# Two transformer layers with YAT and decayed attention, MoE and MLP

A Trainium2 kernel in raw Bass, and a series of changes to it. Each change is traced through the code, then its result is given.

The kernel runs phases A to E, of which layer B (YAT attention) and layer D (softmax attention with a decay factor) walk 128 heads in slots through `each_slot`: two unrolled filling turns, a `Fori` loop of eight heads per trip, and closing slots. In each attention slot the PE writes scores to PSUM banks 0 to 3, transposes probabilities through banks 4 and 5, accumulates values in bank 6 and turns a finished group of four heads in bank 7. ACT and DVE form the probabilities in the four-deep `Y`, evacuate the transposes into `PT`, and the DVE copies the group result to `pvs` and writes `oall`. Engines run their own instruction streams and are ordered only by semaphores such as `scores`, `quot`, `probs`, `turned`, `evac0`, `evac1`, `pv`, `pvs`, `pvT` and `out`. Several start at a nonzero count given by memsets, and layer D continues layer B's counts through `At`.

## The inputs

The reference program's inputs, by name, type and shape:

~~~text
L0_attn_inputs_q: float32 [8, 512, 128]
L0_attn_wq: float32 [128, 128]
L0_attn_bq: float32 [128]
L0_attn_aq: float32 [1]
L0_attn_wk: float32 [128, 128]
L0_attn_bk: float32 [128]
L0_attn_ak: float32 [1]
L0_attn_wv: float32 [128, 128]
L0_attn_bv: float32 [128]
L0_attn_av: float32 [1]
L0_attn_wo: float32 [128, 128]
L0_attn_bo: float32 [128]
L0_ffn_gate_w: float32 [8, 128]
L0_ffn_gate_b: float32 [8]
L0_ffn_rms_w: float32 [8]
L0_ffn_w1: float32 [8, 128, 256]
L0_ffn_b1: float32 [8, 256]
L0_ffn_w2: float32 [8, 256, 128]
L0_ffn_b2: float32 [8, 128]
L0_c: float32 [8, 128]
L0_wmod: float32 [128, 768]
L1_attn_W_q: float32 [128, 128]
L1_attn_W_k: float32 [128, 128]
L1_attn_W_v: float32 [128, 128]
L1_attn_W_o: float32 [128, 128]
L1_attn_W_down_kv: float32 [128, 32]
L1_attn_W_up_k: float32 [32, 128]
L1_attn_W_up_v: float32 [32, 128]
L1_ffn_W1: float32 [512, 128]
L1_ffn_b1: float32 [512]
L1_ffn_W2: float32 [128, 512]
L1_ffn_b2: float32 [128]
L1_ffn_scale: float32 []
L1_c: float32 [8, 128]
L1_wmod: float32 [128, 768]
~~~

## The kernel

This version passes the check below. Parts that the changes do not touch are left out, as marked.

~~~python
import math
from itertools import zip_longest
from contextlib import ExitStack
import numpy as np
import concourse.bass as bass
from concourse import mybir
F32 = mybir.dt.float32
BF16 = mybir.dt.bfloat16
U32 = mybir.dt.uint32
ALU = mybir.AluOpType
ACT = mybir.ActivationFunctionType
AX_X = mybir.AxisListType.X
B, S, D = 8, 512, 128
H, DH = 16, 8
P = 128
NT = S // P
GH = 4
NG = H // GH
GROUPS = B * NG
HEADS = B * H
SPLITS = 3
KROWS = SPLITS * SPLITS * DH
VC = DH + 1
EX, HID = 8, 256
EU = EX * HID // P
MH = 512
MU = MH // P
LN_EPS = 1e-5
ATT_EPS = 1e-5
RMS_EPS = float(np.finfo(np.float32).eps)
NORM_EPS = 1e-6
YAT_BASE = math.sqrt(D) / math.log(1 + D)
DOT_SCALE = 1 / math.sqrt(D)
ZERO_GUARD = 1e-12
SA, CA, GA, SB, CB, GB = range(6)
LAYER = {"B": 0, "D": 1}
LAG = {"B": 3, "D": 2}
UNROLL = 8
OUT_LAG = 6
FILL = 2
PAIR = 2
TURNS = B // PAIR
class Order:
    def __init__(self, eng, sem, base):
        self.eng, self.sem, self.base, self.n = eng, sem, base, 0
    def __call__(self, ins):
        self.n += 1
        ins.then_inc(self.sem, 1)
        self.eng.wait_ge(self.sem, self.base + self.n)
OWN = {"dveA": 34, "dveC": 38, "dveE": 16, "actA": 2, "actC": 3, "actE": 1}
def own_base(eng, ph, i):
    before = sum(OWN[eng + q] * TURNS for q in "ACE"[:"ACE".index(ph)])
    return i * OWN[eng + ph] + before
SCORES0 = 2 * GH * 2 - 7
TURNED0 = 13
QUOT0 = 3
PV0 = 2
DOWN0 = 4
STACK = 2 * SPLITS * SPLITS * 16
class At:
    def __init__(self, turn, L):
        self.place = turn * 2
        self.turn = turn + LAYER[L] * (HEADS // UNROLL)
        self.group, self.head = self.turn * 2, self.turn * UNROLL
def build(nc, xT, cT, wmod, wqkv, bqkv, alpha, wo0, bo0, gwT, gb, rms, w1, b1, w2, b2,
          l1w, l1down, l1up, l1wo, mw1, mb1, mw2, mb2, scale, ident_in, blk_in, decay_in,
          parts, x1, out):
    ctx = ExitStack()
    with ctx:
        def sb(name, shape, dt=F32):
            return ctx.enter_context(nc.sbuf_tensor(name, shape, dt))
        sems = {}
        def sem(name):
            if name not in sems:
                sems[name] = ctx.enter_context(nc.semaphore(name))
            return sems[name]
        vall = sb("vall", [P, GROUPS, NT, GH, VC])
        vg = sb("vg", [P, 2, NT, GH, 32])
        oall = sb("oall", [P, GROUPS, NT, GH * DH])
        qst = sb("qst", [P, 2, GH, S], BF16)
        kst = sb("kst", [P, 2, GH, S], BF16)
        decay = sb("decay", [P, NT, S])
        big = sb("big", [P, 56 * S])
        small = sb("small", [P, 64])
        mod = sb("mod", [P, B, 12])
        mbs = sb("mbs", [P, PAIR, 12])
        ident = sb("ident", [P, P])
        mean_w = sb("mean_w", [P, P])
        ones = sb("ones", [P, P])
        blk = sb("blk", [P, P])
        wmod_sb = big[:, 46 * S:49 * S].rearrange("p (l m) -> p l m", l=2)
        c_sb = sb("c_sb", [P, 2, B])
        sil = sb("sil", [P, 4, 2, B])
        w_qkv = sb("w_qkv", [P, 3, D])
        b_qkv = sb("b_qkv", [P, 3])
        al = sb("al", [P, 3])
        s_base = sb("s_base", [P, 3])
        s_yat = sb("s_yat", [P, 3])
        wn = sb("wn", [P, 3])
        wo0_sb = sb("wo0_sb", [P, D])
        bo0_sb = sb("bo0_sb", [P, 1])
        gw_sb = sb("gw_sb", [P, EX])
        gb_sb = sb("gb_sb", [P, EX])
        rms_sb = sb("rms_sb", [P, EX])
        w1_sb = big[:, 46 * S:50 * S].rearrange("p (u c) -> p u c", u=EU)
        b1_sb = sb("b1_sb", [P, EU])
        w2_sb = big[:, 50 * S:54 * S].rearrange("p (u c) -> p u c", u=EU)
        b2_sb = sb("b2_sb", [P, EX])
        b2s = sb("b2s", [P, 1])
        l1w_sb = sb("l1w_sb", [P, 3, D])
        dn_sb = sb("dn_sb", [P, 32])
        up_sb = sb("up_sb", [32, 2, D])
        wo1_sb = sb("wo1_sb", [P, D])
        mw1_sb = sb("mw1_sb", [P, MH])
        mb1_sb = sb("mb1_sb", [P, MU])
        mw2_sb = sb("mw2_sb", [P, MU, D])
        mb2_sb = sb("mb2_sb", [P, 1])
        sc_sb = sb("sc_sb", [P, 1])
        ps = ctx.enter_context(nc.psum_tensor("ps", [P, 8, 512], F32))
        HS = NT * S
        Y = [big[:, n * HS:(n + 1) * HS] for n in range(4)]
        A = [big[:, (4 + n) * HS:(5 + n) * HS] for n in range(2)]
        PT = [big[:, (6 + 4 * n) * HS:(10 + 4 * n) * HS].rearrange("p (j t s) -> p j t s", j=GH, t=NT)
# ... lines 124 to 130 left out
                def at(*slots):
                    for n in slots:
                        yield big[:, (23 * p + n) * S:(23 * p + n + 1) * S]
# ... lines 134 to 143 left out
            def bank(self, n):
                return ps[:, 4 * self.p + n, :]
            def sem(self, ph, name):
                return sem(f"{ph}{self.p}_{name}")
# ... lines 148 to 152 left out
        nb = sb("nb", [P, 4, NT])
        rec = sb("rec", [P, 2, NT * GH])
        def bank(n):
            return ps[:, n, :]
        block = ctx.enter_context(nc.Block())
        def wait_apart(eng, s, value):
            if not isinstance(value, int):
                value = eng.to_reg(value)
            eng.wait_ge(sem("loaded"), LOADED)
            eng.wait_ge(s, value)
        def in_turns(*steps):
            for _ in zip_longest(*steps):
                pass
        def norm_mean(w):
            nc.tensor.matmul(w.bank(0), mean_w[:, :], w.xb, start=True, stop=True)\
              .then_inc(w.sem("N", "mean"), 1)
        def norm_var(pe, w, n):
            pe.wait_ge(w.sem("N", "sq"), n + 1)
            nc.tensor.matmul(w.bank(1), mean_w[:, :], w.sq, start=True, stop=True)\
              .then_inc(w.sem("N", "var"), 1)
        def norm_pe(pe, w, n):
            pe.wait_ge(w.sem("N", "x"), n + (1 - TURNS))
            norm_mean(w)
            yield
            norm_var(pe, w, n)
            yield
        def norm_act(act, own, w, n):
            act.wait_ge(w.sem("N", "xc"), n + 1)
            nc.scalar.activation(w.sq, w.xc, ACT.Square).then_inc(w.sem("N", "sq"), 1)
            yield
            act.wait_ge(w.sem("N", "v"), n + 1)
            own(nc.scalar.activation(w.r, w.v, ACT.Ln))
            nc.scalar.activation(w.r, w.r, ACT.Exp, scale=-0.5).then_inc(w.sem("N", "r"), 1)
            yield
        def newton(own, v, r, t):
            own(nc.vector.tensor_tensor(t, r, r, ALU.mult))
            own(nc.vector.tensor_tensor(t, t, v, ALU.mult))
            own(nc.vector.tensor_scalar(t, t, -0.5, 1.5, ALU.mult, ALU.add))
            own(nc.vector.tensor_tensor(r, r, t, ALU.mult))
# ... lines 192 to 200 left out
            own(nc.vector.tensor_tensor(w.h, w.xc, w.r, ALU.mult))
            nc.vector.tensor_scalar(w.h, w.h, w.mb[:, gain:gain + 1], w.mb[:, shift:shift + 1],
                                    ALU.mult, ALU.add).then_inc(w.sem("N", "h"), 1)
            yield
        def split(own, w, src, dst, done):
            own(nc.vector.tensor_copy(dst[:, 0, :], src))
            own(nc.vector.tensor_tensor(w.rest, src, dst[:, 0, :], ALU.subtract))
            own(nc.vector.tensor_copy(dst[:, 1, :], w.rest))
            own(nc.vector.tensor_tensor(w.rest, w.rest, dst[:, 1, :], ALU.subtract))
            nc.vector.tensor_copy(dst[:, 2, :], w.rest).then_inc(done, 1)
        def store_parts(sp, ph, layer, w, i, o):
            sp.wait_ge(w.sem(ph, ("pq", "pk")[o]), i + 1 + o)
            for a in range(SPLITS):
                dst = parts[layer, o, bass.ds(i * PAIR + w.p, 1), :, a, :, :].rearrange("o h d t -> (o h) d t")
                sp.dma_start(dst, (w.pq, w.pk)[o][:, a, :]).then_inc(w.sem(ph, "stored"), 16)
        def parts_stored(eng, ph):
            for w in work:
                eng.wait_ge(w.sem(ph, "stored"), 16 + TURNS * 2 * SPLITS * 16)
        def load_x(sp, ph, src, w, i, done):
            wait_apart(sp, done, i + 1)
            sp.dma_start(w.xb, src[:, bass.ts(i * PAIR + w.p, S)]).then_inc(w.sem("N", "load"), 16)
        def values_to_groups(own, w, i, n):
            by = w.bank(n).rearrange("p (t g j d) -> p g t j d", t=NT, g=NG, j=GH)
            for g in range(NG):
                own(nc.vector.tensor_copy(vall[:, bass.ds(i * (PAIR * NG) + (w.p * NG + g), 1), :, :, 0:DH]
                                          .rearrange("p o t j d -> p (o t) j d"), by[:, g]))
        def batch_in_pool(pool, ph, w, i, done, with_out):
            wait_apart(pool, done, i + 1)
            nc.gpsimd.tensor_copy(w.mb, mod[:, bass.ds(i * PAIR + w.p, 1), :].rearrange("p o m -> p (o m)"))\
              .then_inc(w.sem("N", "mb"), 1)
            if with_out:
                for g in range(NG):
                    nc.gpsimd.tensor_copy(
                        w.os.rearrange("p (t g c) -> p t g c", t=NT, g=NG)[:, :, g, :],
                        oall[:, bass.ds(i * (PAIR * NG) + (w.p * NG + g), 1), :, :].rearrange("p o t c -> p (o t) c"))\
                      .then_inc(w.sem(ph, "os"), 1)
        def attn_out_pe(pe, ph, w, i, n, wo):
            pe.wait_ge(w.sem(ph, "os"), i * NG + NG)
            for t in range(NT):
                last = nc.tensor.transpose(w.bank(0)[:, t * P:(t + 1) * P], w.os[:, t * P:(t + 1) * P],
                                           ident[:, :])
            last.then_inc(w.sem("O", "oT"), 1)
            yield
            pe.wait_ge(w.sem("O", "oTs"), n + 1)
            nc.tensor.matmul(w.bank(1), wo[:, :], w.oT, start=True, stop=True)\
              .then_inc(w.sem("O", "ao"), 1)
            yield
        def attn_out_dve(dve, own, ph, w, i, n, bias, gate):
            dve.wait_ge(w.sem("O", "oT"), n + 1)
            nc.vector.tensor_copy(w.oT, w.bank(0)).then_inc(w.sem("O", "oTs"), 1)
            yield
            dve.wait_ge(w.sem("N", "mb"), i + (TURNS * "ACE".index(ph) + 1))
            dve.wait_ge(w.sem("N", "load"), i * 16 + (TURNS * "ACE".index(ph) + 1) * 16)
            dve.wait_ge(w.sem("O", "ao"), n + 1)
            own(nc.vector.tensor_scalar(w.ao, w.bank(1), bias, w.mb[:, gate:gate + 1], ALU.add, ALU.mult))
            nc.vector.tensor_tensor(w.xb, w.xb, w.ao, ALU.add).then_inc(w.sem("N", "x"), 1)
            yield
        def mlp_pe(pe, ph, w, i, n, up, down):
            def rise(u):
                if u >= 2:
                    pe.wait_ge(w.sem(ph, "gelu"), i * n + (u - 1))
                nc.tensor.matmul(w.bank(u % 2), up(u), w.h, start=True, stop=True)\
                  .then_inc(w.sem(ph, "up"), 1)
            rise(0)
            rise(1)
            yield
            for u in range(n):
                if u + 2 < n:
                    rise(u + 2)
                pe.wait_ge(w.sem(ph, "gelu"), i * n + (u + 1))
                nc.tensor.matmul(w.bank(2), down(u), w.g[u % 4], start=(u == 0), stop=(u == n - 1))\
                  .then_inc(w.sem(ph, "down"), 1)
                yield
        def mlp_act(act, ph, w, i, n, bias):
            for u in range(n):
                act.wait_ge(w.sem(ph, "down"), i * n + (u + 1))
                act.wait_ge(w.sem(ph, "up"), i * n + (u + 1))
                nc.scalar.activation(w.g[u % 4], w.bank(u % 2), ACT.Gelu, bias=bias[:, u:u + 1])\
                  .then_inc(w.sem(ph, "gelu"), 1)
                yield
        def each_slot(eng, L, slot):
            for turn in range(FILL):
                for s in range(UNROLL):
                    slot(s, At(turn, L), lambda n, turn=turn: turn * UNROLL + n >= 0)
            with eng.Fori(FILL, HEADS // UNROLL) as i:
                at = At(i, L)
                for s in range(UNROLL):
                    slot(s, at, lambda n: True)
            end = At(HEADS // UNROLL, L)
            for s in range(LAG[L] + OUT_LAG):
                slot(s, end, lambda n: n < 0)
        def attn_sp(sp, L):
            src_of = [parts[LAYER[L], o].rearrange("b (g j) a d t -> (b g) j a d t", g=NG) for o in range(2)]
            with sp.Fori(0, GROUPS // 2) as i:
                for g in range(2):
                    sp.wait_ge(sem("scores"), At(i, L).head * 2 + (8 * g + 1))
                    for a in range(SPLITS):
                        for r in range(SPLITS):
                            row = (a * SPLITS + r) * DH
                            for o, st, part in ((0, qst, r), (1, kst, a)):
                                src = src_of[o][bass.ds(i * 2 + g, 1), :, part, :, :]
                                sp.dma_start(st[row:row + DH, g, :, :], src.rearrange("o j d t -> d (o j) t"))\
                                  .then_inc(sem(f"stack{g}"), 16)
        def attn_pool(pool, L):
            with pool.Fori(0, GROUPS // 2) as i:
                for g in range(2):
                    wait_apart(pool, sem("pv"), At(i, L).group + (g + 1))
                    nc.gpsimd.tensor_copy(
                        vg[:, g, :, :, 0:VC],
                        vall[:, bass.ds(i * 2 + g, 1), :, :, :].rearrange("p o t j c -> p (o t) j c"))\
                      .then_inc(sem("vg"), 1)
        def attn_pe(pe, L, wait_read):
            def scores(n, at):
                par = (n // GH) % 2
                if n % GH == 0:
                    pe.wait_ge(sem(f"stack{par}"), at.turn * STACK + STACK)
                for c in range(2):
                    wait_read(n, c, at)
                    for t in (2 * c, 2 * c + 1):
                        last = nc.tensor.matmul(bank(t), qst[:, par, n % GH, t * P:(t + 1) * P],
                                                kst[:, par, n % GH, :], start=True, stop=True)
                    last.then_inc(sem("scores"), 1)
            def transposes(n, at):
                pe.wait_ge(sem("probs"), at.head + (n + 1))
                for kt in range(NT):
                    pe.wait_ge(sem(f"evac{kt % 2}"), at.head * 2 + (2 * n + kt // 2 + 1))
                    for t in range(NT):
                        last = nc.tensor.transpose(ps[:, 4 + kt % 2, t * P:(t + 1) * P],
                                                   Y[n % 4][:, t * S + kt * P:t * S + (kt + 1) * P], ident[:, :])
                    last.then_inc(sem("turned"), 1)
            def values(n, kt, at):
                g, par = n // GH, (n // GH) % 2
                if kt == 0:
                    for k in range(2):
                        pe.wait_ge(sem(f"evac{k}"), at.head * 2 + (8 * g + 9))
                    pe.wait_ge(sem("vg"), at.group + (g + 1))
                    pe.wait_ge(sem("pvs"), at.group + (g + 1))
                for j in range(GH):
                    last = nc.tensor.matmul(ps[32 * j:32 * j + 32, 6, :], vg[:, par, kt, j, :], PT[par][:, j, kt, :],
                                            start=(kt == 0), stop=(kt == NT - 1))
                if kt == NT - 1:
                    last.then_inc(sem("pv"), 1)
            def by_token(n, at):
                g, par = n // GH, (n // GH) % 2
                pe.wait_ge(sem("pvs"), at.group + (g + 2))
                pe.wait_ge(sem("out"), at.group + (g + 1))
                for t in range(NT):
                    last = nc.tensor.transpose(ps[:, 7, t * P:(t + 1) * P], pvs[:, par, t * P:(t + 1) * P],
                                               ident[:, :])
                last.then_inc(sem("pvT"), 1)
            def slot(s, at, on):
                if on(s):
                    scores(s, at)
                n = s - LAG[L]
                if on(n):
                    transposes(n, at)
                if n % GH == 0 and on(n - 2 * GH):
                    by_token(n - 2 * GH, at)
                if on(n - GH):
                    values(n - GH, n % GH, at)
            each_slot(pe, L, slot)
        def group_out_dve(dve, L, n, at, on):
            m = n - n % GH - 2 * GH
            g, par = m // GH, (m // GH) % 2
            if n % GH == 0 and on(m):
                dve.wait_ge(sem("pv"), at.group + (g + 1 + PV0))
                nc.vector.tensor_copy(pvs[:, par, :], bank(6)).then_inc(sem("pvs"), 1)
            if n % GH == 1 and on(m):
                dve.wait_ge(sem("pvT"), at.group + (g + 1))
                by = bank(7).rearrange("p (m c) -> p m c", c=32)
                nc.vector.reciprocal(rec[:, par, :], by[:, :, DH]).then_inc(sem("rec"), 1)
                dve.wait_ge(sem("rec"), at.group + (g + 1))
                dst = oall[:, bass.ds(at.place + g, 1), :, :].rearrange("p o t (j d) -> p (o t j) d", d=DH)
                nc.vector.tensor_tensor(dst, by[:, :, 0:DH],
                                        rec[:, par, :].unsqueeze(2).broadcast_to([P, NT * GH, DH]), ALU.mult)\
                  .then_inc(sem("out"), 1)
        def attn1_act(act):
            def slot(s, at, on):
                if on(s):
                    act.wait_ge(sem("turned"), at.head * 4 + (4 * s + 1))
                    for c in range(2):
                        act.wait_ge(sem("scores"), at.head * 2 + (2 * s + c + 1 + SCORES0))
                        nc.scalar.activation(Y[s % 4][:, c * 2 * S:(c + 1) * 2 * S],
                                             ps[:, 2 * c:2 * c + 2, :].rearrange("p a s -> p (a s)"),
                                             ACT.Square).then_inc(sem("scored"), 1)
                n = s - 1
                if on(n):
                    act.wait_ge(sem("abs"), at.head + (n + 1))
                    nc.scalar.activation(A[n % 2], A[n % 2], ACT.Ln).then_inc(sem("ln"), 1)
                    act.wait_ge(sem("ln"), at.head + (n + 1))
                    nc.scalar.activation(A[n % 2], A[n % 2], ACT.Exp, scale=-2.0).then_inc(sem("inv"), 1)
                n = s - 2
                if on(n):
                    act.wait_ge(sem("bias"), at.head + (n + 1))
                    for t in range(NT):
                        sl = Y[n % 4][:, t * S:(t + 1) * S]
                        last = nc.scalar.activation(sl, sl, ACT.Exp, bias=nb[:, n % 4, t:t + 1], scale=0.5)
                    last.then_inc(sem("probs"), 1)
            each_slot(act, "B", slot)
        def attn1_dve(dve):
            def evac(n, kt, at):
                dve.wait_ge(sem("turned"), at.head * 4 + (4 * n + kt + 1 + TURNED0))
                nc.vector.tensor_copy(PT[(n // GH) % 2][:, n % GH, kt, :], bank(4 + kt % 2))\
                  .then_inc(sem(f"evac{kt % 2}"), 1)
            def slot(s, at, on):
                if on(s):
                    dve.wait_ge(sem("scored"), at.head * 2 + (2 * s + 4))
                    nc.vector.tensor_scalar(Y[s % 4], Y[s % 4], 1.0, ZERO_GUARD, ALU.subtract, ALU.subtract)\
                      .then_inc(sem("den"), 1)
                    dve.wait_ge(sem("den"), at.head + (s + 1))
                    nc.vector.tensor_scalar(A[s % 2].bitcast(U32), Y[s % 4].bitcast(U32), 0x7fffffff, None,
                                            ALU.bitwise_and).then_inc(sem("abs"), 1)
                n, m = s - 1, s - 3
                group_out_dve(dve, "B", m, at, on)
                if on(m):
                    evac(m, 0, at)
                    evac(m, 1, at)
                for t in range(NT):
                    if on(n):
                        if t == 0:
                            wait_apart(dve, sem("inv"), at.head + (n + 1))
                        sl = slice(t * S, (t + 1) * S)
                        nc.vector.tensor_tensor_reduce(out=Y[n % 4][:, sl], in0=Y[n % 4][:, sl], in1=A[n % 2][:, sl],
                                                       scale=-1.0, scalar=-3e38, op0=ALU.mult, op1=ALU.max,
                                                       accum_out=mx[:, n % 4, t:t + 1]).then_inc(sem("quot"), 1)
                    if on(m) and t in (1, 2):
                        evac(m, t + 1, at)
                if on(n):
                    dve.wait_ge(sem("quot"), at.head * 4 + (4 * n + 4 + QUOT0))
                    nc.vector.tensor_scalar(nb[:, n % 4, :], mx[:, n % 4, :], -0.5, None, ALU.mult)\
                      .then_inc(sem("bias"), 1)
            each_slot(dve, "B", slot)
        def attn2_act(act):
            def slot(s, at, on):
                for t in range(NT):
                    n = s - 1
                    if on(n):
                        if t == 0:
                            act.wait_ge(sem("bias"), at.head + (n + 1))
                        sl = Y[n % 4][:, t * S:(t + 1) * S]
                        ins = nc.scalar.activation(sl, sl, ACT.Exp, bias=nb[:, n % 4, t:t + 1], scale=DOT_SCALE)
                        if t == NT - 1:
                            ins.then_inc(sem("probs"), 1)
                    n = s - 2
                    if on(n) and t % 2:
                        act.wait_ge(sem("turned"), at.head * 4 + (4 * n + t + 1 + TURNED0))
                        nc.scalar.activation(PT[(n // GH) % 2][:, n % GH, t, :], bank(5), ACT.Copy)\
                          .then_inc(sem("evac1"), 1)
            each_slot(act, "D", slot)
        def attn2_dve(dve):
            def slot(s, at, on):
                for t in range(NT):
                    if on(s):
                        if t == 0:
                            dve.wait_ge(sem("turned"), at.head * 4 + (4 * s + 1))
                        wait_apart(dve, sem("scores"), at.head * 2 + (2 * s + t // 2 + 1 + SCORES0))
                        nc.vector.tensor_tensor_reduce(out=Y[s % 4][:, t * S:(t + 1) * S], in0=bank(t),
                                                       in1=decay[:, t, :],
                                                       scale=1.0, scalar=-3e38, op0=ALU.mult, op1=ALU.max,
                                                       accum_out=mx[:, s % 4, t:t + 1]).then_inc(sem("quot"), 1)
                    n = s - 2
                    if on(n) and t % 2 == 0:
                        dve.wait_ge(sem("turned"), at.head * 4 + (4 * n + t + 1 + TURNED0))
                        nc.vector.tensor_copy(PT[(n // GH) % 2][:, n % GH, t, :], bank(4)).then_inc(sem("evac0"), 1)
                if on(s):
                    dve.wait_ge(sem("quot"), at.head * 4 + (4 * s + 4 + QUOT0))
                    nc.vector.tensor_scalar(nb[:, s % 4, :], mx[:, s % 4, :], -DOT_SCALE, None, ALU.mult)\
                      .then_inc(sem("bias"), 1)
                group_out_dve(dve, "D", s - 2, at, on)
            each_slot(dve, "D", slot)
        loads = [(c_sb[:, :, :], cT), (wmod_sb[:, :, :], wmod), (mean_w[:, :], blk_in[:, 0, :]),
                 (ident[:, :], ident_in), (blk[:, :], blk_in[:, 1, :]), (ones[:, :], blk_in[:, 2, :]),
                 (w_qkv[:, :, :], wqkv), (b_qkv[:, :], bqkv), (al[:, :], alpha.partition_broadcast(P)),
                 (decay[:, :, :], decay_in), (wo0_sb[:, :], wo0), (bo0_sb[:, :], bo0), (gw_sb[:, :], gwT),
                 (gb_sb[:, :], gb.partition_broadcast(P)), (rms_sb[:, :], rms.partition_broadcast(P)),
                 (b1_sb[:, :], b1), (b2_sb[:, :], b2),
                 (l1w_sb[:, :, :], l1w), (dn_sb[:, :], l1down), (up_sb[:, :, :], l1up), (wo1_sb[:, :], l1wo),
                 (mw1_sb[:, :], mw1), (mb1_sb[:, :], mb1), (mw2_sb[:, :, :], mw2), (mb2_sb[:, :], mb2),
                 (sc_sb[:, :], scale.partition_broadcast(P))]
        LOADED = 16 * len(loads)
        @block.sync
        def _(sp):
            for dst, src in loads:
                sp.dma_start(dst, src).then_inc(sem("loaded"), 16)
            sp.wait_ge(sem("modps"), 1)
            with sp.Fori(0, TURNS) as i:
                for w in work:
                    load_x(sp, "A", xT, w, i, w.sem("A", "pk"))
                for o in range(2):
                    for w in work:
                        store_parts(sp, "A", 0, w, i, o)
            parts_stored(sp, "A")
            sp.wait_ge(sem("zeros"), 4)
            attn_sp(sp, "B")
            sp.wait_ge(sem("out"), GROUPS + 1)
            sp.dma_start(w1_sb, w1).then_inc(sem("experts"), 16)
            sp.dma_start(w2_sb, w2).then_inc(sem("experts"), 16)
            with sp.Fori(0, TURNS) as i:
                for w in work:
                    wait_apart(sp, w.sem("C", "xst"), i * 16 + 16)
                    load_x(sp, "C", xT, w, i, w.sem("C", "pk"))
                for w in work:
                    sp.wait_ge(w.sem("N", "x"), i * 2 + 2)
                    sp.dma_start(x1[:, bass.ts(i * PAIR + w.p, S)], w.xb).then_inc(w.sem("C", "xst"), 16)
                for o in range(2):
                    for w in work:
                        store_parts(sp, "C", 1, w, i, o)
            parts_stored(sp, "C")
            for w in work:
                sp.wait_ge(w.sem("C", "xst"), 16 + 16 * TURNS)
            attn_sp(sp, "D")
            sp.wait_ge(sem("out"), 2 * GROUPS + 1)
            with sp.Fori(0, TURNS) as i:
                for w in work:
                    load_x(sp, "E", x1, w, i, w.sem("E", "res"))
                for w in work:
                    sp.wait_ge(w.sem("E", "res"), i + 2)
                    sp.dma_start(out[:, bass.ts(i * PAIR + w.p, S)], w.res).then_inc(w.sem("E", "outd"), 16)
            for w in work:
                sp.wait_ge(w.sem("E", "outd"), 16 + 16 * TURNS)
        @block.gpsimd
        def _(pool):
            first = [("scored", 2), ("quot", QUOT0), ("turned", TURNED0), ("scores", SCORES0), ("pv", PV0),
                     ("pvs", 1), ("out", 1), ("evac0", 1), ("evac1", 1)]
            for p in range(PAIR):
                first += [(f"A{p}_pk", 1), (f"C{p}_pk", 1), (f"E{p}_res", 1), (f"A{p}_stored", 16),
                          (f"C{p}_stored", 16), (f"C{p}_xst", 16), (f"E{p}_outd", 16),
                          (f"C{p}_down", DOWN0), (f"E{p}_down", DOWN0)]
            for n, (name, count) in enumerate(first):
                nc.gpsimd.memset(small[:, n:n + 1], 0.0).then_inc(sem(name), count)
            nc.gpsimd.memset(s_base[:, :], YAT_BASE).then_inc(sem("base"), 1)
            nc.gpsimd.memset(vg[:, :, :, :, :], 0.0).then_inc(sem("zeros"), 1)
            nc.gpsimd.memset(vall[:, :, :, :, DH:VC], 1.0).then_inc(sem("zeros"), 1)
            pool.wait_ge(sem("loaded"), LOADED)
            pool.wait_ge(sem("base"), 1)
            nc.gpsimd.tensor_tensor(s_yat[:, :], s_base[:, :], al[:, :], ALU.pow).then_inc(sem("yat"), 1)
            pool.wait_ge(sem("mod"), 1)
            with pool.Fori(0, TURNS) as i:
                for w in work:
                    batch_in_pool(pool, "A", w, i, w.sem("A", "pk"), False)
            for w in work:
                pool.wait_ge(w.sem("A", "pk"), TURNS + 1)
            pool.wait_ge(sem("zeros"), 4)
            attn_pool(pool, "B")
# ... lines 545 to 555 left out
        def first_guess(act, own, ready, v, r, done, i):
            act.wait_ge(ready, i + 1)
            own(nc.scalar.activation(r, v, ACT.Ln))
            nc.scalar.activation(r, r, ACT.Exp, scale=-0.5).then_inc(done, 1)
# ... lines 560 to 575 left out
        def c_act(act, w, i):
            own = Order(act, w.sem("N", "act"), own_base("act", "C", i))
            yield from norm_act(act, own, w, i * 2 + TURNS)
            first_guess(act, own, w.sem("C", "ms"), w.tiny[:, 0:4], w.tiny[:, 4:8], w.sem("C", "rms"), i)
            yield
            act.wait_ge(w.sem("C", "lm"), i + 1)
            nc.scalar.activation(w.t[:, 32:64], w.t[:, 0:32], ACT.Exp, scale=2.0).then_inc(w.sem("C", "le"), 1)
            yield
            yield from mlp_act(act, "C", w, i, EU, b1_sb)
            yield from norm_act(act, own, w, i * 2 + (TURNS + 1))
            assert own.n == OWN["actC"]
        def e_act(act, w, i):
            own = Order(act, w.sem("N", "act"), own_base("act", "E", i))
            yield from norm_act(act, own, w, i + 3 * TURNS)
            yield from mlp_act(act, "E", w, i, MU, mb1_sb)
            assert own.n == OWN["actE"]
# ... lines 592 to 678 left out
        def _(pe):
# ... lines 680 to 693 left out
            pe.wait_ge(sem("zeros"), 4)
            attn_pe(pe, "B", lambda n, c, at: pe.wait_ge(sem("scored"), at.head * 2 + (2 * n + c + 1)))
            with pe.Fori(0, TURNS) as i:
                in_turns(*(c_pe(pe, w, i) for w in work))
            attn_pe(pe, "D", lambda n, c, at: pe.wait_ge(sem("quot"), at.head * 4 + (4 * n + 2 * c + 1)))
            with pe.Fori(0, TURNS) as i:
                in_turns(*(e_pe(pe, w, i) for w in work))
# ... lines 701 to 731 left out
        def c_dve(dve, w, i):
# ... lines 733 to 738 left out
            by_expert = lambda v: v[:, :].unsqueeze(1).broadcast_to([P, NT, EX])
            by_token = lambda c: tiny[:, c:c + NT].unsqueeze(2).broadcast_to([P, NT, EX])
            dve.wait_ge(w.sem("C", "lg"), i + 1)
            own(nc.vector.tensor_tensor(lg, w.bank(2)[:, 0:32].rearrange("p (t e) -> p t e", e=EX),
# ... lines 743 to 749 left out
            newton(own, tiny[:, 0:4], tiny[:, 4:8], tiny[:, 16:20])
            own(nc.vector.tensor_tensor(lg, lg, by_token(4), ALU.mult))
            own(nc.vector.tensor_tensor(lg, lg, by_expert(rms_sb), ALU.mult))
            own(nc.vector.reduce_max(tiny[:, 8:12], lg, axis=AX_X))
            nc.vector.tensor_tensor(lg, lg, by_token(8), ALU.subtract).then_inc(w.sem("C", "lm"), 1)
            yield
            dve.wait_ge(w.sem("C", "le"), i + 1)
# ... lines 757 to 784 left out
        def e_dve(dve, w, i):
# ... lines 786 to 790 left out
            for m in range(MU):
                own(nc.vector.tensor_scalar(w.evm[0:32, m * P:(m + 1) * P], w.ev[:, 0, :],
                                            ident[0:32, 2 * m:2 * m + 1], None, ALU.mult))
            turned = w.ev[:, 0, :].rearrange("p (r t) -> p t r", t=MU)
            for m in range(MU):
                dst = w.ev2[0:32, :].rearrange("p (t i r) -> p t i r", t=MU, i=MU)[:, :, m, :]
                ins = nc.vector.tensor_scalar(dst, turned, ident[0:32, 2 * MU + 2 * m:2 * MU + 2 * m + 1],
                                              None, ALU.mult)
                if m < MU - 1:
# ... lines 800 to 852 left out
def kernel(**inputs):
# ... lines 854 to 888 left out
    for name, v in lay.items():
        arrays[f"in_{name}"] = np.ascontiguousarray(v)
        args[name] = nc.dram_tensor(f"in_{name}", v.shape, mybir.dt.from_np(v.dtype), kind="ExternalInput").ap()
    x1 = nc.dram_tensor("x1", (D, B * S), F32, kind="Internal").ap()
    parts = nc.dram_tensor("parts", (2, 2, B, H, SPLITS, DH, S), BF16, kind="Internal").ap()
    out = nc.dram_tensor("out_0", (D, B * S), F32, kind="ExternalOutput").ap()
# ... lines 895 to 898 left out
~~~

## The check

Each version is built for the chip and then run in the instruction-level simulator with its race detector on. The run must end, and the outputs must be finite and agree with the reference within bounds. A version can fail by a data race (a PSUM bank conflict among them), a semaphore race, a deadlock, NaN or inf, wrong values, a read of memory that it has not written, or a refusal by the build. The simulator fills memory that was never written with NaN and refuses most reads of bytes that still belong to an earlier tile.

## Change 1, to the kernel above

~~~diff
--- before.py
+++ after.py
@@ -459,9 +459,9 @@
                                                        scale=1.0, scalar=-3e38, op0=ALU.mult, op1=ALU.max,
                                                        accum_out=mx[:, s % 4, t:t + 1]).then_inc(sem("quot"), 1)
                     n = s - 2
-                    if on(n) and t % 2 == 0:
-                        dve.wait_ge(sem("turned"), at.head * 4 + (4 * n + t + 1 + TURNED0))
-                        nc.vector.tensor_copy(PT[(n // GH) % 2][:, n % GH, t, :], bank(4)).then_inc(sem("evac0"), 1)
+                    if on(n) and t % 2:
+                        dve.wait_ge(sem("turned"), at.head * 4 + (4 * n + t + TURNED0))
+                        nc.vector.tensor_copy(PT[(n // GH) % 2][:, n % GH, t - 1, :], bank(4)).then_inc(sem("evac0"), 1)
                 if on(s):
                     dve.wait_ge(sem("quot"), at.head * 4 + (4 * s + 4 + QUOT0))
                     nc.vector.tensor_scalar(nb[:, s % 4, :], mx[:, s % 4, :], -DOT_SCALE, None, ALU.mult)\
~~~

In `attn2_dve`, the copies of `bank(4)` into `PT` for tiles 0 and 2 move from the even `t` to the following odd `t`, after that step's reduction, with indices shifted to match. Two things are to be checked: whether the `turned` wait still names the tile that the copy reads, and whether the later `evac0` increments leave no circular wait with `attn_pe` through `scores` and `quot`.

For odd `t` the new wait asks for `at.head * 4 + (4 * n + t + TURNED0)`. With `t` 1 and 3 this equals what the old line asked with `t` 0 and 2. `turned` starts at 13 and gains one per tile, attached to the tile's last transpose; the Trainium skill's page "TensorE: Matmul & The Clock Gate" states that matmuls complete in program order. The two values therefore mark tiles 0 and 2 of head `n`, which go to `bank(4)`, and `t - 1` stores them at 0 and 2. Wait and tile agree.

In slot s the PE issues both chunks of `scores(s, at)` before it transposes head s-2. The chunks ask for `quot` counts of head s-1, all raised in the DVE's slot s-1. The copy of tile 0 now follows reductions 0 and 1 of head s, which need chunk 0 and, through `turned`, head s-4, transposed in the PE's slot s-2. It raises the `evac0` count that the transpose of tile 2 awaits. The copy of tile 2 follows reductions 2 and 3, which need chunk 1, also issued ahead of the transposes. No wait points back.

Verdict: it passes the check.

Result: the version passed the check.

## Change 2, to the kernel above

This one passes the check and is taken as given; a later change starts from it.

~~~diff
--- before.py
+++ after.py
@@ -36,7 +36,7 @@
 LAYER = {"B": 0, "D": 1}
 LAG = {"B": 3, "D": 2}
 UNROLL = 8
-OUT_LAG = 6
+OUT_LAG = 7
 FILL = 2
 PAIR = 2
 TURNS = B // PAIR
@@ -278,7 +278,7 @@
                 nc.scalar.activation(w.g[u % 4], w.bank(u % 2), ACT.Gelu, bias=bias[:, u:u + 1])\
                   .then_inc(w.sem(ph, "gelu"), 1)
                 yield
-        def each_slot(eng, L, slot):
+        def each_slot(eng, L, slot, late=0):
             for turn in range(FILL):
                 for s in range(UNROLL):
                     slot(s, At(turn, L), lambda n, turn=turn: turn * UNROLL + n >= 0)
@@ -287,7 +287,7 @@
                 for s in range(UNROLL):
                     slot(s, at, lambda n: True)
             end = At(HEADS // UNROLL, L)
-            for s in range(LAG[L] + OUT_LAG):
+            for s in range(LAG[L] + OUT_LAG + late):
                 slot(s, end, lambda n: n < 0)
         def attn_sp(sp, L):
             src_of = [parts[LAYER[L], o].rearrange("b (g j) a d t -> (b g) j a d t", g=NG) for o in range(2)]
@@ -310,19 +310,20 @@
                         vall[:, bass.ds(i * 2 + g, 1), :, :, :].rearrange("p o t j c -> p (o t) j c"))\
                       .then_inc(sem("vg"), 1)
         def attn_pe(pe, L, wait_read):
-            def scores(n, at):
+            def scores(n, chunks, at):
                 par = (n // GH) % 2
-                if n % GH == 0:
+                if n % GH == 0 and chunks[0] == 0:
                     pe.wait_ge(sem(f"stack{par}"), at.turn * STACK + STACK)
-                for c in range(2):
+                for c in chunks:
                     wait_read(n, c, at)
                     for t in (2 * c, 2 * c + 1):
                         last = nc.tensor.matmul(bank(t), qst[:, par, n % GH, t * P:(t + 1) * P],
                                                 kst[:, par, n % GH, :], start=True, stop=True)
                     last.then_inc(sem("scores"), 1)
-            def transposes(n, at):
-                pe.wait_ge(sem("probs"), at.head + (n + 1))
-                for kt in range(NT):
+            def transposes(n, kts, at):
+                if kts[0] == 0:
+                    pe.wait_ge(sem("probs"), at.head + (n + 1))
+                for kt in kts:
                     pe.wait_ge(sem(f"evac{kt % 2}"), at.head * 2 + (2 * n + kt // 2 + 1))
                     for t in range(NT):
                         last = nc.tensor.transpose(ps[:, 4 + kt % 2, t * P:(t + 1) * P],
@@ -349,23 +350,27 @@
                                                ident[:, :])
                 last.then_inc(sem("pvT"), 1)
             def slot(s, at, on):
+                n = s - LAG[L] - 1
+                if on(n):
+                    transposes(n, (0, 1), at)
                 if on(s):
-                    scores(s, at)
-                n = s - LAG[L]
+                    scores(s, (0, 1) if L == "B" else (0,), at)
                 if on(n):
-                    transposes(n, at)
-                if n % GH == 0 and on(n - 2 * GH):
-                    by_token(n - 2 * GH, at)
+                    transposes(n, (2, 3), at)
+                if n % GH == 1 and on(n - n % GH - 2 * GH):
+                    by_token(n - n % GH - 2 * GH, at)
                 if on(n - GH):
                     values(n - GH, n % GH, at)
-            each_slot(pe, L, slot)
+                if on(s) and L == "D":
+                    scores(s, (1,), at)
+            each_slot(pe, L, slot, 1)
         def group_out_dve(dve, L, n, at, on):
             m = n - n % GH - 2 * GH
             g, par = m // GH, (m // GH) % 2
             if n % GH == 0 and on(m):
                 dve.wait_ge(sem("pv"), at.group + (g + 1 + PV0))
                 nc.vector.tensor_copy(pvs[:, par, :], bank(6)).then_inc(sem("pvs"), 1)
-            if n % GH == 1 and on(m):
+            if n % GH == 2 and on(m):
                 dve.wait_ge(sem("pvT"), at.group + (g + 1))
                 by = bank(7).rearrange("p (m c) -> p m c", c=32)
                 nc.vector.reciprocal(rec[:, par, :], by[:, :, DH]).then_inc(sem("rec"), 1)
~~~

## Change 3, on top of change 2

~~~diff
--- before.py
+++ after.py
@@ -36,7 +36,7 @@
 LAYER = {"B": 0, "D": 1}
 LAG = {"B": 3, "D": 2}
 UNROLL = 8
-OUT_LAG = 7
+OUT_LAG = 6
 FILL = 2
 PAIR = 2
 TURNS = B // PAIR
@@ -310,11 +310,11 @@
                         vall[:, bass.ds(i * 2 + g, 1), :, :, :].rearrange("p o t j c -> p (o t) j c"))\
                       .then_inc(sem("vg"), 1)
         def attn_pe(pe, L, wait_read):
-            def scores(n, chunks, at):
+            def scores(n, at):
                 par = (n // GH) % 2
-                if n % GH == 0 and chunks[0] == 0:
+                if n % GH == 0:
                     pe.wait_ge(sem(f"stack{par}"), at.turn * STACK + STACK)
-                for c in chunks:
+                for c in range(2):
                     wait_read(n, c, at)
                     for t in (2 * c, 2 * c + 1):
                         last = nc.tensor.matmul(bank(t), qst[:, par, n % GH, t * P:(t + 1) * P],
@@ -354,15 +354,13 @@
                 if on(n):
                     transposes(n, (0, 1), at)
                 if on(s):
-                    scores(s, (0, 1) if L == "B" else (0,), at)
+                    scores(s, at)
                 if on(n):
                     transposes(n, (2, 3), at)
-                if n % GH == 1 and on(n - n % GH - 2 * GH):
-                    by_token(n - n % GH - 2 * GH, at)
+                if n % GH == 0 and on(n - 2 * GH):
+                    by_token(n - 2 * GH, at)
                 if on(n - GH):
                     values(n - GH, n % GH, at)
-                if on(s) and L == "D":
-                    scores(s, (1,), at)
             each_slot(pe, L, slot, 1)
         def group_out_dve(dve, L, n, at, on):
             m = n - n % GH - 2 * GH
@@ -370,7 +368,7 @@
             if n % GH == 0 and on(m):
                 dve.wait_ge(sem("pv"), at.group + (g + 1 + PV0))
                 nc.vector.tensor_copy(pvs[:, par, :], bank(6)).then_inc(sem("pvs"), 1)
-            if n % GH == 2 and on(m):
+            if n % GH == 1 and on(m):
                 dve.wait_ge(sem("pvT"), at.group + (g + 1))
                 by = bank(7).rearrange("p (m c) -> p m c", c=32)
                 nc.vector.reciprocal(rec[:, par, :], by[:, :, DH]).then_inc(sem("rec"), 1)
~~~

The change issues both score chunks together again between the two transpose halves in both layers, moves `by_token` and the `rec` step back one slot, and returns `OUT_LAG` to 6. Two things are to be checked: whether the tail slots still reach the last group's `out`, and whether in layer D `scores` can get its `quot` counts before `transposes(n, (2, 3), at)` is issued.

With `OUT_LAG` 6 and `late` 1 the PE has 10 closing slots in layer B and 9 in layer D, so its n reaches 5 and the last group's `by_token` runs at n = 4. The DVE has 9 and 8, so its n also reaches 5, where `n % GH == 1` raises the last `out`. The tails are long enough.

In layer D's first turn `at.head * 4` is 512. PE slot 3 transposes tiles 0 and 1 of head 0, which brings `turned` to 512 + 15, and enters `scores(3, at)`. Chunk 1 asks for `quot` at 512 + 15. In its slot 2 the DVE has added 8 for heads 0 and 1 and three for head 2 to the starting 512 + 3, which gives 512 + 14.

Reduction 3 of head 2 stands behind the copy of tile 2 of head 0, which waits for `turned` at 512 + 16. Only `transposes(n, (2, 3), at)` can raise it, and the PE issues that after chunk 1. The PE waits for reduction 3, reduction 3 for the copy, and the copy for the PE: the circle is closed.

Verdict: it deadlocks.

Result: the version deadlocked.

~~~text
DeadlockException: Deadlock detected!
simulate(): machine quiescent with 38 timeline(s) still parked — deadlock:
  core 0 I-1576: parked on SemWait { wait: SyncWait { sync_type: semaphore, id: 132, ant_name: Some("turned"), wait_mode: sem_ge_imm, wait_value: Some(529), wait_reg: None }, receive_overhead_ns: 8 }
  core 0 I-1578: parked on DeviceAcquire { device: Engine { engine: Activation, component: WAIT_STAGE }, role: OTHER, parts: DeviceParts { mask: 65535, mode: 0 } }
  core 0 I-1579: parked on DeviceAcquire { device: Engine { engine: Activation, component: WAIT_STAGE }, role: OTHER, parts: DeviceParts { mask: 65535, mode: 0 } }
  core 0 I-1581: parked on DeviceAcquire { device: Engine { engine: Activation, component: WAIT_STAGE }, role: OTHER, parts: DeviceParts { mask: 65535, mode: 0 } }
[cut]
~~~

## Change 4, to the kernel above

~~~diff
--- before.py
+++ after.py
@@ -35,6 +35,7 @@
 SA, CA, GA, SB, CB, GB = range(6)
 LAYER = {"B": 0, "D": 1}
 LAG = {"B": 3, "D": 2}
+LATE = {"B": 1, "D": 0}
 UNROLL = 8
 OUT_LAG = 6
 FILL = 2
@@ -278,7 +279,7 @@
                 nc.scalar.activation(w.g[u % 4], w.bank(u % 2), ACT.Gelu, bias=bias[:, u:u + 1])\
                   .then_inc(w.sem(ph, "gelu"), 1)
                 yield
-        def each_slot(eng, L, slot):
+        def each_slot(eng, L, slot, late=0):
             for turn in range(FILL):
                 for s in range(UNROLL):
                     slot(s, At(turn, L), lambda n, turn=turn: turn * UNROLL + n >= 0)
@@ -287,7 +288,7 @@
                 for s in range(UNROLL):
                     slot(s, at, lambda n: True)
             end = At(HEADS // UNROLL, L)
-            for s in range(LAG[L] + OUT_LAG):
+            for s in range(LAG[L] + OUT_LAG + late):
                 slot(s, end, lambda n: n < 0)
         def attn_sp(sp, L):
             src_of = [parts[LAYER[L], o].rearrange("b (g j) a d t -> (b g) j a d t", g=NG) for o in range(2)]
@@ -320,9 +321,10 @@
                         last = nc.tensor.matmul(bank(t), qst[:, par, n % GH, t * P:(t + 1) * P],
                                                 kst[:, par, n % GH, :], start=True, stop=True)
                     last.then_inc(sem("scores"), 1)
-            def transposes(n, at):
-                pe.wait_ge(sem("probs"), at.head + (n + 1))
-                for kt in range(NT):
+            def transposes(n, kts, at):
+                if kts[0] == 0:
+                    pe.wait_ge(sem("probs"), at.head + (n + 1))
+                for kt in kts:
                     pe.wait_ge(sem(f"evac{kt % 2}"), at.head * 2 + (2 * n + kt // 2 + 1))
                     for t in range(NT):
                         last = nc.tensor.transpose(ps[:, 4 + kt % 2, t * P:(t + 1) * P],
@@ -349,11 +351,13 @@
                                                ident[:, :])
                 last.then_inc(sem("pvT"), 1)
             def slot(s, at, on):
+                n = s - LAG[L] - LATE[L]
+                if on(n) and LATE[L]:
+                    transposes(n, (0, 1), at)
                 if on(s):
                     scores(s, at)
-                n = s - LAG[L]
                 if on(n):
-                    transposes(n, at)
+                    transposes(n, (2, 3) if LATE[L] else (0, 1, 2, 3), at)
                 if n % GH == 0 and on(n - 2 * GH):
                     by_token(n - 2 * GH, at)
                 if on(n - GH):
~~~

For layer B, the change runs the PE's transposes and later stages one slot later and splits the transposes around `scores`; layer D keeps its order, and `each_slot` gains an unused `late` argument. Two things are to be checked: whether the PE's unextended tail still reaches the last `by_token`, and whether the `turned` waits protecting `Y` can be met without a circular wait among PE, ACT and DVE.

`each_slot(pe, L, slot)` still gives the PE `LAG[L] + OUT_LAG` = 9 closing slots in layer B, s from 0 to 8, and n is now s-4, up to 4. The last `values` step falls at n = 3, slot 7, and `by_token(-4, at)` at n = 4, slot 8. It asks for `pvs` at 33, which is 1 plus 32 copies, the last in DVE slot 7, and for `out` at 32, which is 1 plus 31 groups. DVE slot 8 then finds `pvT`. The tail reaches the last group.

In layer B, ACT's slot s waits until head s-4 has all four tiles in `turned` before it overwrites `Y[s % 4]`. The PE transposes that head in its own slot s. Tiles 0 and 1 need `probs` from ACT's slot s-2 and the copies of tiles 2 and 3 of head s-5 from the DVE's slot s-2. `scores(s, at)` needs `scored` of head s-1, from ACT's slot s-1. Tiles 2 and 3 need copies of tiles 0 and 1 in the DVE's slot s-1, which follow `scored` of head s-1 and a `group_out_dve` step fed by the PE's slot s-1. None needs ACT's slot s, so the wait is met. Layer D skips the first call and passes `(0, 1, 2, 3)`, its old order.

Verdict: it passes the check.

Result: the version passed the check.

## Change 5, on top of change 4

This one passes the check and is taken as given; a later change starts from it.

~~~diff
--- before.py
+++ after.py
@@ -362,7 +362,7 @@
                     by_token(n - 2 * GH, at)
                 if on(n - GH):
                     values(n - GH, n % GH, at)
-            each_slot(pe, L, slot)
+            each_slot(pe, L, slot, LATE[L])
         def group_out_dve(dve, L, n, at, on):
             m = n - n % GH - 2 * GH
             g, par = m // GH, (m // GH) % 2
~~~

## Change 6, on top of change 5

~~~diff
--- before.py
+++ after.py
@@ -357,7 +357,7 @@
                 if on(s):
                     scores(s, at)
                 if on(n):
-                    transposes(n, (2, 3) if LATE[L] else (0, 1, 2, 3), at)
+                    transposes(n, (2, 3), at)
                 if n % GH == 0 and on(n - 2 * GH):
                     by_token(n - 2 * GH, at)
                 if on(n - GH):
~~~

The change replaces the conditional tile list of the second `transposes` call in `attn_pe` with the fixed list `(2, 3)` for both layers. Two things are to be checked: whether every head of each layer still has all four tiles transposed and counted in `turned`, and whether each head's first transpose still follows a wait on `probs`.

In layer B `LATE[L]` is 1, so tiles 0 and 1 go out ahead of `scores` and tiles 2 and 3 after it, four counts per head. In layer D `LATE[L]` is 0, so `if on(n) and LATE[L]:` skips the first call, and the list `(2, 3)` is all that a head gets.

The PE reaches head 0 of layer D in slot 2, with kt = 2 first. It waits for `evac0` at 256 + 2. The count starts at 1 and layer B's 128 heads added two each, so it stands at 256 + 1. The missing one is the DVE's copy of tile 0 of this head, also in slot 2, which waits for `turned` at 512 + 14. `turned` is 13 plus 512, and no call made in layer D transposes tile 0. The PE waits for the copy and the copy for the PE, so both stop.

The wait on `probs` is guarded by `if kts[0] == 0:`, so layer D has lost it too, and its transposes no longer wait through `probs` for ACT's writes to `Y`. That fault is never reached, because the `evac0` wait precedes layer D's first transpose.

Verdict: it deadlocks.

Result: the version deadlocked.

~~~text
DeadlockException: Deadlock detected!
simulate(): machine quiescent with 53 timeline(s) still parked — deadlock:
  core 0 I-1572: parked on SemWait { wait: SyncWait { sync_type: semaphore, id: 132, ant_name: Some("turned"), wait_mode: sem_ge_imm, wait_value: Some(527), wait_reg: None }, receive_overhead_ns: 8 }
  core 0 I-1573: parked on DeviceAcquire { device: Engine { engine: Activation, component: WAIT_STAGE }, role: OTHER, parts: DeviceParts { mask: 65535, mode: 0 } }
  core 0 I-1574: parked on DeviceAcquire { device: Engine { engine: Activation, component: WAIT_STAGE }, role: OTHER, parts: DeviceParts { mask: 65535, mode: 0 } }
  core 0 I-1576: parked on DeviceAcquire { device: Engine { engine: Activation, component: WAIT_STAGE }, role: OTHER, parts: DeviceParts { mask: 65535, mode: 0 } }
[cut]
~~~

## Change 7, to the kernel above

~~~diff
--- before.py
+++ after.py
@@ -365,7 +365,7 @@
             if n % GH == 0 and on(m):
                 dve.wait_ge(sem("pv"), at.group + (g + 1 + PV0))
                 nc.vector.tensor_copy(pvs[:, par, :], bank(6)).then_inc(sem("pvs"), 1)
-            if n % GH == 1 and on(m):
+            if n % GH == 2 and on(m):
                 dve.wait_ge(sem("pvT"), at.group + (g + 1))
                 by = bank(7).rearrange("p (m c) -> p m c", c=32)
                 nc.vector.reciprocal(rec[:, par, :], by[:, :, DH]).then_inc(sem("rec"), 1)
~~~

The change moves the `rec` and `out` step of `group_out_dve` from the slot where `n % GH == 1` to the slot where `n % GH == 2`, in both layers. Two things are to be checked: whether `by_token` and `values` can still get their `out` and `pvs` counts without a circular wait, and whether the closing slots of `each_slot` reach this step for the last group.

For group g the PE's `by_token` runs at n = 4g + 8 and needs `out` of group g-1, which the moved step now raises at n = 4g + 6, two slots earlier. Its `pvs` copy stays at n = 4g + 8 and needs `pv` from n = 4g + 7. `values` needs `pvs` of the group before, also unmoved. `pvT` comes at n = 4g + 8 and is read at 4g + 10. No circle arises there.

The closing turn has `LAG[L] + OUT_LAG` slots, 9 in layer B, and the DVE calls `group_out_dve` with s-3, so n ends at 5. The last group has m = -4, and with `n % GH == 2` its step needs n = 6. It is never issued. `out` ends layer B at 1 plus 31.

The SP waits at `sp.wait_ge(sem("out"), GROUPS + 1)`, one more than that. Only a later `group_out_dve`, in layer D, could add it. Layer D's scores need `stack` counts at 17 times `STACK`; layer B supplied 16, and the rest come from `attn_sp(sp, "D")`, behind the SP's wait. The kernel cannot advance.

Verdict: it deadlocks.

Result: the version deadlocked.

~~~text
DeadlockException: Deadlock detected!
simulate(): machine quiescent with 26 timeline(s) still parked — deadlock:
  core 0 I-1383: parked on SemWait { wait: SyncWait { sync_type: semaphore, id: 153, ant_name: Some("N0_xc"), wait_mode: sem_ge_reg, wait_value: None, wait_reg: Some("Activation_tmp_1380") }, receive_overhead_ns: 8 }
  core 0 I-1385: parked on DeviceAcquire { device: Engine { engine: Activation, component: WAIT_STAGE }, role: OTHER, parts: DeviceParts { mask: 65535, mode: 0 } }
  core 0 I-1387: parked on DeviceAcquire { device: Engine { engine: Activation, component: WAIT_STAGE }, role: OTHER, parts: DeviceParts { mask: 65535, mode: 0 } }
  core 0 I-281: parked on SemWait { wait: SyncWait { sync_type: semaphore, id: 114, ant_name: Some("out"), wait_mode: sem_ge_imm, wait_value: Some(33), wait_reg: None }, receive_overhead_ns: 0 }
[cut]
~~~
